# A change to a kernel

A Trainium2 kernel in raw Bass. Each change is traced through the code before it is run; then its result is given, and at the end why.

## The inputs

From the reference program:

~~~python
kernel_name = 'mk_sandwich_d1_jaxref_r8_95c36d'
~~~

The reference program's inputs, by name, type and shape:

~~~text
L0_attn_x: float32 [32, 256, 128]
L0_attn_W_in: float32 [3072, 128]
L0_attn_b_in: float32 [3072]
L0_attn_W_out: float32 [128, 1024]
L0_attn_b_out: float32 [128]
L0_ffn_ln1_w: float32 [128]
L0_ffn_ln1_b: float32 [128]
L0_ffn_in_proj_w: float32 [384, 128]
L0_ffn_in_proj_b: float32 [384]
L0_ffn_out_proj_w: float32 [128, 128]
L0_ffn_out_proj_b: float32 [128]
L0_ffn_ln2_w: float32 [128]
L0_ffn_ln2_b: float32 [128]
L0_ffn_router_w: float32 [8, 128]
L0_ffn_w1: float32 [8, 128, 256]
L0_ffn_w2: float32 [8, 256, 128]
~~~

## The kernel

This version passes the check below. Parts that the changes do not touch are left out, as marked.

~~~python
from contextlib import ExitStack
import numpy as np
import concourse.bass as bass
from concourse import mybir
ALU = mybir.AluOpType
ACT = mybir.ActivationFunctionType
AXIS_X = mybir.AxisListType.X
F32 = mybir.dt.float32
F32R = mybir.dt.float32r
BF16 = mybir.dt.bfloat16
ROWS, COLS, D = 32, 256, 128
HEADS, HEAD_DIM = 16, 64
HALF = HEAD_DIM // 2
QUADS, PAIRS = HEADS // 4, HEADS // 2
FEATS = HEADS * HEAD_DIM
# ... lines 16 to 20 left out
EXPERTS, TOP, FF = 8, 2, 256
CC = 16
TOK, CHUNKS = CC * ROWS, COLS // CC
CT = TOK // 128
BANKS = 4
HI, LO = 0, 1
Q_SIDE, K_SIDE = 0, 1
BLOCKS = ((0, 0, COLS), (1, COLS, 128))
KEYS = COLS + 128
class Row:
    def __init__(self, pair, k, total=ROWS):
        self.pair, self.k, self.total = pair, k, total
        self.parity = k % 2
        self.static = isinstance(pair, int)
    def __add__(self, n):
        return Row(self.pair, self.k + n, self.total)
    def number(self):
        return self.pair * 2 + self.k
    def exists(self):
        return not self.static or 0 <= self.number() < self.total
    def count(self, per_row, k):
        return self.pair * (2 * per_row) + (self.k * per_row + k)
    def count_of_parity(self, per_row, k):
        return self.pair * per_row + (self.k // 2 * per_row + k)
def wait(engine, semaphore, value):
    if isinstance(value, int) and value <= 0:
        return
    engine.wait_ge(semaphore, value)
# ... lines 49 to 52 left out
def attention_part(nc, x, w_qkv, w_out, bias_qk, bias_v, bias_out, turns, identity, masks, x1, second):
    ctx = ExitStack()
    with ctx:
        def sb(name, shape, dt=F32):
            return ctx.enter_context(nc.sbuf_tensor(name, shape, dt))
        def ps(name, shape, dt=F32):
            return ctx.enter_context(nc.psum_tensor(name, shape, dt))
        def sem(name):
            return ctx.enter_context(nc.semaphore(name))
        wqkv_sb = sb("wqkv_sb", [D, 3 * FEATS])
        w_hl = sb("w_hl", [D, 2, 3 * FEATS], F32R)
        wout_sb = sb("wout_sb", [128, PAIRS, D])
        bqk_sb = sb("bqk_sb", [128, 2 * PAIRS])
        bv_sb = sb("bv_sb", [128, PAIRS])
        bout_sb = sb("bout_sb", [1, D])
# ... lines 68 to 71 left out
        mask_sb = sb("mask_sb", [128, COLS])
# ... lines 73 to 75 left out
        x_res = [sb(f"x_res{i}", [128, TILES, D]) for i in range(2)]
        stat_in = sb("stat_in", [128, TILES, 6])
        mv_in = sb("mv_in", [128, TILES, 2])
# ... lines 79 to 85 stand in the diff
        qk = [sb(f"qk{i}", [128, 2, PAIRS, COLS]) for i in range(2)]
        v_sb = [sb(f"v_sb{i}", [128, TILES, FEATS]) for i in range(2)]
        neg_max = [sb(f"neg_max{i}", [128, 2, 2]) for i in range(4)]
# ... lines 89 to 92 left out
        heads_T = [sb(f"heads_T{i}", [128, PAIRS, COLS]) for i in range(2)]
# ... lines 94 to 100 left out
        turned_p = ps("turned_p", [128, 1024])
        heads_p = [turned_p[:, 512:512 + COLS], turned_p[:, 0:COLS]]
        qk_p = ps("qk_p", [128, 512])
        side_p = ps("side_p", [128, 512])
        w_loaded = [sem(f"w_loaded{i}") for i in range(3)]
        ident_loaded = sem("ident_loaded")
        first_loaded = sem("first_loaded")
        const_loaded = sem("const_loaded")
        const_act = sem("const_act")
# ... lines 110 to 115 stand in the diff
        x_loaded = [sem(f"x_loaded{i}") for i in range(2)]
        res_loaded = [sem(f"res_loaded{i}") for i in range(2)]
        x_stored = [sem(f"x_stored{i}") for i in range(2)]
        ln_stat = sem("ln_stat")
        ln_step = sem("ln_step")
# ... lines 121 to 127 stand in the diff
        swapped = [sem(f"swapped{i}") for i in range(4)]
        rotated = sem("rotated")
# ... lines 130 to 143 left out
        SIDE_JOB = ["v2", "v3", "out0", None, "out1", "xT", "v0", "v1"]
        SIDE_ROW = {"v2": 0, "v3": 0, "v0": 1, "v1": 1, "out0": -1, "out1": -1, "xT": 2}
# ... lines 146 to 151 stand in the diff
            return row.static and row.number() == ROWS - 1
        def out_bank(row, t):
            return qk_p if is_last(row) and t == 1 else side_p
        def wait_side_free(pe, b, place):
            n, at = place, b
            while True:
                n -= 1
                if n < 0:
                    n, at = n + PAIRS, at + -1
                job = SIDE_JOB[n]
                if job and side_row(job, at).exists():
                    row = side_row(job, at)
                    if job[0] == "v":
# ... lines 165 to 171 stand in the diff
            for b in range(-2, 4):
                run(Row(0, b))
            with engine.Fori(2, ROWS // 2 - 1) as pair:
# ... lines 175 to 180 left out
        def _(sp):
            def load_weights(part):
                of = slice(part * FEATS, (part + 1) * FEATS)
                sp.dma_start(wqkv_sb[:, of], w_qkv[:, of]).then_inc(w_loaded[part], 16)
            def load_x(row):
                wait(sp, ln_step, (row + -2).count(3, 3))
                sp.dma_start(x_in[row.parity][:, :, :], x[row.number()]).then_inc(x_loaded[row.parity], 16)
            def swap_halves(row, n):
                swap_when = ((turned, row.count(8, n + 1)), (rotated, row.count(8, n - 3)))
                if not row.static:
                    swap_when = [(semaphore, sp.to_reg(count)) for semaphore, count in swap_when]
                for semaphore, count in swap_when:
                    wait(sp, semaphore, count)
                for to in range(4):
                    of = to ^ 1
                    sp.dma_start(swapped_b[n % 4][32 * to:32 * to + 32, :, :],
                                 turned_ab[n % 4][32 * of:32 * of + 32, 1, :, :]).then_inc(swapped[n % 4], 16)
            def step(b):
                prev, old = b + -1, b + -2
                for n in range(PAIRS):
                    if n == 0 and (b + 2).exists():
                        load_x(b + 2)
# ... lines 203 to 215 stand in the diff
            steps(sp, step)
            for i in range(2):
                sp.wait_ge(x_stored[i], 16 * (ROWS // 2))
        @block.gpsimd
        def _(pool):
            def add_turned(row, n):
                j, side = divmod(n, 2)
                pool.wait_ge(swapped[n % 4], row.count(2 * 64, 64 * (n // 4 + 1)))
                pool.wait_ge(turned, row.count(8, n + 1))
# ... lines 225 to 235 stand in the diff
                pool.tensor_tensor(p[:, :, COLS:KEYS], p[:, :, COLS:KEYS],
                                   i[:, 1, :].unsqueeze(2).to_broadcast([128, 2, 128]), ALU.mult)
# ... lines 238 to 251 stand in the diff
            steps(pool, step)
        @block.scalar
        def _(act):
# ... lines 255 to 262 stand in the diff
                act.wait_ge(w_loaded[part], 16)
                act.activation(w_hl[:, HI, of], wqkv_sb[:, of], ACT.Copy).then_inc(w_hi, 1)
            def copy_bias():
                act.wait_ge(bias_ready, 1)
                for t in range(TILES):
                    act.activation(ball_sb[:, t, :], turned_p[:, 512:512 + D], ACT.Copy).then_inc(const_act, 1)
            def root(mean_var, out_log, out, done, row):
                act.activation(out_log[:, :], mean_var[:, :, 1], ACT.Ln, bias=eps_col[:, 0:1]).then_inc(done, 1)
                act.wait_ge(done, row.count(2, 1))
                act.activation(out[:, :], out_log[:, :], ACT.Exp, scale=-0.5).then_inc(done, 1)
            def copy_values(row, job):
                half, t = divmod(int(job[1]), 2)
                act.wait_ge(v_ready, row.count(4, int(job[1]) + 1))
                wait(act, heads_ready, (row + -2).count(PAIRS, PAIRS))
                act.activation(v_sb[row.parity][:, t, half * 512:half * 512 + 512], side_p[:, :],
                               ACT.Copy).then_inc(v_copied, 1)
            def copy_turned(row, u):
                act.wait_ge(probsT_ready, row.count(PAIRS, u + 1))
                wait(act, heads_ready, row.count(PAIRS, u - 1))
                act.activation(probs_T[u % 2][:, :], turned_p[:, 0:2 * KEYS], ACT.Copy).then_inc(probsT_copied, 1)
            def copy_heads(row, u):
                act.wait_ge(heads_ready, row.count(PAIRS, u + 1))
                wait(act, out_ready, (row + -2).count(2, 2))
                act.activation(heads_T[row.parity][:, u, :], heads_p[u % 2], ACT.Copy).then_inc(heads_done, 1)
            def exponentials(row, u, h):
                act.wait_ge(max_done, row.count(2 * PAIRS, 2 * u + h + 1))
                wait(act, probsT_ready, row.count(PAIRS, u - 3))
                for t, at, keys in BLOCKS:
                    last = act.activation(probs[u % 4][:, h, at:at + keys], scores[u % 2][:, h, at:at + keys], ACT.Exp, scale=-1.0,
                                          bias=neg_max[u % 4][:, t, h:h + 1], accum_out=sums[u % 4][:, t, h:h + 1])
# ... lines 293 to 295 left out
            def step(b):
                old, new = b + -2, b + 2
# ... lines 298 to 300 left out
                def empty_side(place):
                    job = SIDE_JOB[place]
                    if not job or not side_row(job, b).exists():
                        return
                    if job[0] == "v":
                        copy_values(side_row(job, b), job)
                    if job[0] == "x":
# ... lines 308 to 315 stand in the diff
                    if s == 0 and old.exists():
                        act.wait_ge(out_step, old.count(6, 4))
                        root(mv_out, ln_out, rstd_out, out_root, old)
                    if s == 1 and new.exists():
                        act.wait_ge(ln_step, new.count(3, 1))
                        root(mv_in, ln_in, rstd_in, ln_root, new)
                    ahead, u = unit(b, 2 * s, 2)
# ... lines 323 to 341 left out
        def _(dve):
            dve.memset(eps_col[:, :], EPS).then_inc(eps_made, 1)
            dve.memset(ones_row[:, :], 1.0)
            def split_low(part):
                of = slice(part * FEATS, (part + 1) * FEATS)
                dve.wait_ge(w_hi, part + 1)
                dve.tensor_tensor(w_hl[:, LO, of], wqkv_sb[:, of], w_hl[:, HI, of].bitcast(F32), ALU.subtract).then_inc(w_lo, 1)
            def wait_tables():
                dve.wait_ge(const_loaded, 16 * 4)
            def add_out_bias():
                dve.wait_ge(bv_product, 1)
                dve.tensor_tensor(bsum_sb[:, :], turned_p[0:1, 0:D], bout_sb[:, :], ALU.add).then_inc(bsum_made, 1)
            def normalise(row):
                dve.wait_ge(x_loaded[row.parity], row.count_of_parity(16, 16))
# ... lines 356 to 363 left out
            def normalise_end(row):
                xs = x_in[row.parity]
                dve.wait_ge(ln_root, row.count(2, 2))
                wait(dve, xT_ready, row.count(1, 0))
                for t in range(TILES):
# ... lines 369 to 374 stand in the diff
                wait(dve, swapped[n % 4], row.count(2 * 64, 64 * (n // 4)))
# ... lines 376 to 382 stand in the diff
            def maxima(row, u):
                dve.wait_ge(scores_ready, row.count(PAIRS, u + 1))
                wait(dve, exp_done, row.count(PAIRS, u - 3))
                for h in range(2):
                    for t, at, keys in BLOCKS:
                        s = scores[u % 2][:, h, at:at + keys]
                        last = dve.tensor_tensor_reduce(s, s, mask_sb[:, COLS - keys:COLS], -1.0, 3.0e38, ALU.add, ALU.min,
                                                        neg_max[u % 4][:, t, h:h + 1])
                    last.then_inc(max_done, 1)
            def invert_sums(row, u):
                dve.wait_ge(exp_done, row.count(PAIRS, u + 1))
                wait(dve, weighed, row.count(PAIRS, u - 3))
# ... lines 395 to 409 left out
            def finish_end(row):
# ... lines 411 to 416 left out
                dve.wait_ge(res_loaded[row.parity], row.count_of_parity(16, 16))
                wait(dve, x_stored[row.parity], row.count_of_parity(16, 0))
                dve.tensor_tensor(x_new[row.parity][:, :, :], att[:, :, :], x_res[row.parity][:, :, :],
                                  ALU.add).then_inc(out_step, 1)
            def step(b):
                nxt, prev, old, new = b + 1, b + -1, b + -2, b + 2
                if b.static and b.number() == -1:
                    dve.wait_ge(first_loaded, 16 * 2)
                    for part in range(2):
                        split_low(part)
                if b.static and b.number() == 0:
                    dve.wait_ge(const_act, 2)
                for s in range(STEPS):
                    row, u = unit(b, 2 * s, 2)
# ... lines 431 to 436 stand in the diff
                        turn(nxt, 2 * s)
                    if s == 0 and old.exists():
                        finish_end(old)
                    if s == 1 and new.exists():
                        normalise_end(new)
                    if s in (1, 2) and prev.exists():
# ... lines 443 to 454 stand in the diff
                if b.static and b.number() == -1:
                    add_out_bias()
            for number in range(-2, ROWS + 2):
                step(Row(0, number))
        @block.tensor
        def _(pe):
# ... lines 461 to 466 stand in the diff
                pe.wait_ge(bsum_made, 1)
                pe.matmul(turned_p[:, 512:512 + D], ones_row[:, :], bsum_sb[:, :], start=True, stop=True).then_inc(bias_ready, 1)
# ... lines 469 to 480 stand in the diff
            def out_product(row, t, pairs):
                pe.wait_ge(heads_done, row.count(PAIRS, pairs[-1] + 1))
                for p in pairs:
                    last = pe.matmul(out_bank(row, t)[:, 0:D], heads_T[row.parity][:, p, 128 * t:128 * t + 128],
                                     wout_sb[:, p, :], start=p == 0, stop=p == PAIRS - 1, skip_group_check=True)
                return last
            def side_job(job, row):
                if job[0] == "o":
                    out_product(row, int(job[3]), range(PAIRS)).then_inc(out_ready, 1)
                elif job[0] == "x":
                    pe.wait_ge(ln_step, row.count(3, 3))
                    for t in range(TILES):
# ... lines 493 to 504 stand in the diff
            def score(row, u):
                wait(pe, exp_done, row.count(PAIRS, u - 1))
                if u % 2 == 0:
                    pe.wait_ge(rotated, row.count(8, u + 2))
                q, k = qk[row.parity][:, Q_SIDE, u, :], qk[row.parity][:, K_SIDE, u, :]
                for t, at, keys in BLOCKS:
                    first = COLS - 128 if t == 0 else 0
                    for h in range(2):
                        of = slice(64 * h, 64 * h + 64)
# ... lines 514 to 516 left out
            def turn_probs(row, u):
                pe.wait_ge(weighed, row.count(PAIRS, u + 1))
                wait(pe, probsT_copied, row.count(PAIRS, u))
                wait(pe, heads_done, row.count(PAIRS, u - 1 + u % 2))
# ... lines 521 to 524 left out
            def weigh_values(row, u):
# ... lines 526 to 528 left out
                for t, first, of in ((0, 0, 0), (1, 128, 256)):
                    for h in range(2):
                        f = (2 * u + h) * HEAD_DIM
                        at = h * KEYS + of
                        last = pe.matmul(heads_p[u % 2][64 * h:64 * h + 64, first:COLS], v[:, t, f:f + HEAD_DIM],
                                         p[:, at:at + COLS - first], start=t == 0, stop=t == 1)
                last.then_inc(heads_ready, 1)
            def step(b):
                nxt = b + 1
                def side(place):
# ... lines 539 to 545 stand in the diff
                    if b.exists():
                        turn_probs(b, 2 * s)
                    ahead, u = unit(b, 2 * s, 2)
                    if ahead.exists():
                        score(ahead, u)
                        score(ahead, u + 1)
# ... lines 552 to 556 left out
                    if b.exists():
                        pe.wait_ge(probsT_copied, b.count(PAIRS, 2 * s + 1))
                    elif before.exists():
                        pe.wait_ge(probsT_copied, before.count(PAIRS, m + 1))
                    if before.exists():
                        weigh_values(before, m)
                    if s == 0 and is_last(before) and not b.exists():
                        for t in range(TILES):
                            out_product(before, t, range(PAIRS - 1, PAIRS)).then_inc(out_ready, 1)
                    if b.exists():
                        weigh_values(b, 2 * s)
                    if s == 0 and b.static and b.number() == -1:
                        pe.wait_ge(w_lo, 1)
# ... lines 570 to 572 left out
                    if ending:
                        pe.wait_ge(turned, b.count(8, 8))
# ... lines 575 to 580 left out
                    if s == 0 and b.static and b.number() == -1:
                        pe.wait_ge(w_lo, 2)
# ... lines 583 to 589 left out
class SecondWeights:
    def __init__(self, nc, ctx, ins):
        def sb(name, shape):
            return ctx.enter_context(nc.sbuf_tensor(name, shape, F32))
        self.ins = ins
        self.win_sb = sb("win_sb", [D, 3 * D])
        self.bin_sb = sb("bin_sb", [128, 3])
        self.wo2_sb = sb("wo2_sb", [D, D])
        self.bo2_sb = sb("bo2_sb", [128, D])
        self.ln_sb = sb("ln_sb", [128, 4])
        self.router_sb = sb("router_sb", [D, EXPERTS])
        self.w1_sb = sb("w1_sb", [D, EXPERTS, FF])
        self.w2_sb = sb("w2_sb", [128, EXPERTS, 2, D])
        self.id_sb = sb("id_sb", [128, 128])
        self.hm_sb = sb("hm_sb", [128, 2, 4])
# ... lines 605 to 617 stand in the diff
def second_part(nc, x1, out, weights):
    ctx = ExitStack()
    with ctx:
        def sb(name, shape, dt=F32):
            return ctx.enter_context(nc.sbuf_tensor(name, shape, dt))
        def ps(name, shape, dt=F32):
            return ctx.enter_context(nc.psum_tensor(name, shape, dt))
        def sem(name):
            return ctx.enter_context(nc.semaphore(name))
        win_sb, bin_sb, wo2_sb, bo2_sb, ln_sb = weights.win_sb, weights.bin_sb, weights.wo2_sb, weights.bo2_sb, weights.ln_sb
        router_sb, w1_sb, w2_sb, id_sb = weights.router_sb, weights.w1_sb, weights.w2_sb, weights.id_sb
        hm_sb, m32_f, tri_sb = weights.hm_sb, weights.m32_f, weights.tri_sb
# ... lines 630 to 655 left out
        oT = sb("oT", [D, TOK])
# ... lines 657 to 679 left out
        down = [ps(f"down{i}", [128, 512]) for i in range(2)]
        bank = [ps(f"bank{i}", [128, 512]) for i in range(BANKS)]
# ... lines 682 to 691 left out
        k_ready = sem("k_ready")
        q_spread = sem("q_spread")
        k_spread = sem("k_spread")
# ... lines 695 to 698 left out
        s_ready = sem("s_ready")
# ... lines 700 to 722 left out
        USES = [("s0", 0, s_less, 4, 1), ("s1", 0, s_less, 4, 2), ("t2", -1, hn2_copied, 1, 1),
# ... lines 724 to 726 left out
        BANK = {use[0]: i % BANKS for i, use in enumerate(USES)}
        def wait_bank(pe, name, i):
            n, at = [use[0] for use in USES].index(name), i
            while True:
                n -= 1
                if n < 0:
                    n, at = n + len(USES), at + -1
                before, offset, semaphore, per, event = USES[n]
                chunk = at + offset
                if BANK[before] == BANK[name] and chunk.exists():
                    return wait(pe, semaphore, chunk.count(per, event))
                if at.static and at.number() < -3:
                    return
        def steps(engine, run):
            for i in range(-1, 4):
                run(Row(0, i, CHUNKS))
            with engine.Fori(2, CHUNKS // 2 - 1) as pair:
                run(Row(pair, 0, CHUNKS))
                run(Row(pair, 1, CHUNKS))
            for i in range(CHUNKS - 2, CHUNKS + 2):
# ... lines 747 to 752 stand in the diff
        @block.sync
        def _(sp):
            def step(i):
                nxt, m, t = i + 1, i + -1, i + -2
                if nxt.exists():
                    wait(sp, ln1, (nxt + -2).count(4, 4))
                    sp.dma_start(xb[nxt.parity][:, :, :], x1_chunks[nxt.number()]).then_inc(xb_loaded[nxt.parity], 16)
                if m.exists():
                    wait(sp, ln3, (m + -2).count(4, 4))
                    sp.dma_start(xr[m.parity][:, :, :], x1_chunks[m.number()]).then_inc(xr_loaded[m.parity], 16)
                if t.exists():
                    sp.wait_ge(ln3, t.count(4, 4))
                    for c in range(4):
                        sp.dma_start(out_chunks[t.number(), c], fin[t.parity][32 * c:32 * c + 32, :, :]).then_inc(stored[t.parity], 16)
            steps(sp, step)
            for i in range(2):
                sp.wait_ge(stored[i], 64 * (CHUNKS // 2))
        @block.gpsimd
        def _(pool):
# ... lines 772 to 787 left out
            def step(i):
                nxt, m, t = i + 1, i + -1, i + -2
                if m.exists():
# ... lines 791 to 793 left out
                    pool.tensor_tensor(hn2_hl[:, LO, :], hn2T[:, :], hn2_hl[:, HI, :].bitcast(F32), ALU.subtract).then_inc(hn2_lo, 1)
# ... lines 795 to 797 left out
                if nxt.exists():
# ... lines 799 to 801 left out
                    pool.tensor_tensor(y0[nxt.parity][:, :, :], y0[nxt.parity][:, :, :],
                                       bo2_sb[:, :].unsqueeze(1).to_broadcast([128, CT, D]), ALU.add).then_inc(y0_biased, 1)
# ... lines 804 to 813 left out
        def _(act):
            act.wait_ge(c_made, 2)
            def gelu(m, e):
                for half in range(2):
                    act.wait_ge(up_ready, m.count(16, 2 * e + half + 1))
                    if half == 0:
# ... lines 820 to 827 stand in the diff
                for n in heads:
                    act.activation(to[:, :, n, :], bank[BANK[name]][:, :].rearrange("p (c s) -> p c s", c=CC),
                                   ACT.Identity, bias=bias_x[:, side, n:n + 1],
                                   scale=hm_sb[:, side, n:n + 1]).then_inc(done, 1)
            def copy_attended(i):
                act.wait_ge(o_ready, i.count(1, 1))
                wait(act, r_ready, i.count(1, 0))
                act.activation(oT[:, :], bank[BANK["o"]][:, :], ACT.Identity, bias=bin_sb[:, 2:3]).then_inc(o_copied, 1)
            def place_values(i, heads):
# ... lines 837 to 840 left out
                for n in heads:
                    of = slice(32 * n, 32 * n + 32)
                    act.activation(v_x[of, :, :].rearrange("p c (g n f) -> p n (c g) f", g=4, n=4)[:, n, :, :],
                                   v_T[of, :].rearrange("p (a f) -> p a f", f=HD2), ACT.Copy).then_inc(v_spread, 1)
            def step(i):
                nxt, m = i + 1, i + -1
                for k in range(8):
                    if k == 0 and m.exists():
# ... lines 849 to 855 stand in the diff
                    if k == 0 and i.exists():
                        wait(act, p_step, i.count(4, 0))
                        for half in range(2):
                            of = slice(half * CC // 2, (half + 1) * CC // 2)
                            act.wait_ge(s_less, i.count(4, 2 * half + 2))
                            act.activation(p_exp[:, of, :, :], s_sub[:, of, :, :], ACT.Exp, scale=HD2 ** -0.5).then_inc(p_ready, 1)
# ... lines 862 to 867 left out
                    if k == 5 and nxt.exists():
                        act.wait_ge(t1_ready, nxt.count(1, 1))
                        wait(act, v2_ready, nxt.count(1, 0))
                        act.activation(hnT[:, :], bank[BANK["t1"]][:, :], ACT.Identity, bias=ln_sb[:, 1:2],
# ... lines 872 to 878 stand in the diff
            weights.wait_loaded(dve)
            dve.tensor_copy(id_half[:, :], id_sb[:, :])
            dve.tensor_copy(m32_sb[:, :, :], m32_f[:, :, :])
            for side in range(2):
                last = dve.tensor_scalar(bias_x[:, side, :], hm_sb[:, side, :], bin_sb[:, side:side + 1], None, ALU.mult)
            last.then_inc(c_made, 1)
            dve.wait_ge(c_made, 2)
            def split_w1():
# ... lines 887 to 895 stand in the diff
                for t in range(CT):
                    last = dve.bn_stats(stats[:, t, :], src[:, t, :])
# ... lines 898 to 919 left out
            def router_math(m, part):
# ... lines 921 to 926 left out
                if part == 0:
                    dve.wait_ge(l_ready, m.count(1, 1))
                    then(dve.tensor_reduce(l_max[:, :], logits, AXIS_X, ALU.max))
                    dve.tensor_tensor(l_sub[:, :, :], logits, l_max[:, :].unsqueeze(2).to_broadcast([128, CT, EXPERTS]),
                                      ALU.subtract).then_inc(route, 1)
# ... lines 932 to 947 left out
            def less_maxima(i):
                wait(dve, p_ready, i.count(2, 0))
                for j in range(4):
                    s = bank[BANK[f"s{j}"]][:, :].rearrange("p (a b) -> p a b", b=ROWS)
                    to = smax[:, 4 * j:4 * j + 4, :].rearrange("p c g -> p (c g)")
                    dve.wait_ge(s_ready, i.count(4, j + 1))
                    dve.tensor_reduce(to, s, AXIS_X, ALU.max).then_inc(s_max, 1)
                    dve.wait_ge(s_max, i.count(4, j + 1))
                    dve.tensor_tensor(s_sub[:, 4 * j:4 * j + 4, :, :].rearrange("p c g t -> p (c g) t"), s,
                                      to.unsqueeze(2).to_broadcast([128, 16, ROWS]), ALU.subtract).then_inc(s_less, 1)
            def step(i):
                nxt, m, t = i + 1, i + -1, i + -2
                for k in range(8):
# ... lines 961 to 967 left out
                    if k == 0 and nxt.exists():
                        dve.wait_ge(xb_loaded[nxt.parity], nxt.count_of_parity(16, 16))
# ... lines 970 to 977 left out
                    if k == 1 and i.exists():
# ... lines 979 to 981 left out
                        dve.tensor_tensor(p_exp[:, :, :, :].rearrange("p c g t -> p (c g) t"),
                                          p_exp[:, :, :, :].rearrange("p c g t -> p (c g) t"),
                                          p_inv[:, :, :].rearrange("p c g -> p (c g)").unsqueeze(2).to_broadcast([128, CC * 4, ROWS]),
# ... lines 985 to 987 left out
                    if k == 3 and nxt.exists():
                        dve.wait_ge(ln1_root, nxt.count(4, 4))
                        wait(dve, t1_ready, nxt.count(1, 0))
# ... lines 991 to 1002 stand in the diff
                                      p_exp[:, :, :, :].rearrange("p c g t -> p (c g t)")).then_inc(p_step, 1)
                    if k == 4 and t.exists():
                        dve.wait_ge(gated, t.count(8, 8))
                        statistics(acc[t.parity], st3, mv3, ln3, t, 4, 1)
                    if k == 5 and t.exists():
                        dve.wait_ge(ln3_root, t.count(2, 2))
                        wait(dve, stored[t.parity], t.count_of_parity(64, 0))
                        normalise(acc[t.parity], mv3, root3[:, 1, :], fin[t.parity]).then_inc(ln3, 1)
                        dve.wait_ge(ln3, t.count(4, 3))
                        dve.wait_ge(xr_loaded[t.parity], t.count_of_parity(16, 16))
                        dve.tensor_tensor(fin[t.parity][:, :, :], fin[t.parity][:, :, :], xr[t.parity][:, :, :],
                                          ALU.add).then_inc(ln3, 1)
                    if k == 6 and i.exists():
                        dve.wait_ge(r_ready, i.count(1, 1))
# ... lines 1017 to 1023 stand in the diff
                    if k == 7 and i.exists():
# ... lines 1025 to 1030 stand in the diff
            weights.wait_loaded(pe)
            pe.wait_ge(c_made, 2)
            def first(m, e):
                if e == 0:
                    pe.wait_ge(hn2_hi, m.count(1, 1))
                    if m.static and m.number() == 0:
# ... lines 1037 to 1046 left out
            def second(m, e):
                pe.wait_ge(mid_ready, m.count(16, 2 * e + 2))
                wait(pe, gated, m.count(8, e - 1))
                for t in range(CT):
                    for half in range(2):
                        last = pe.matmul(down[e % 2][:, t * D:(t + 1) * D], mid[e % 2][:, half, 128 * t:128 * t + 128],
                                         w2_sb[:, e, half, :], start=half == 0, stop=half == 1)
# ... lines 1054 to 1062 stand in the diff
                    wait_bank(pe, f"s{j}", i)
                    b = bank[BANK[f"s{j}"]]
                    pe.matmul(b[:, :], id_half[:, :], m32_sb[:, :, :], start=True, stop=False, skip_group_check=True)
# ... lines 1066 to 1069 left out
                    last.then_inc(s_ready, 1)
            def attend(i):
                pe.wait_ge(p_step, i.count(4, 4))
                pe.wait_ge(v_spread, i.count(4, 4))
                for c in range(CC):
                    for g in range(4):
                        last = pe.matmul(bank[BANK["o"]][32 * g:32 * g + 32, ROWS * c:ROWS * c + ROWS],
                                         v_x[:, c, 32 * g:32 * g + 32], p_T[:, c, g, :], start=True, stop=True)
# ... lines 1078 to 1086 stand in the diff
                nxt, m, t = i + 1, i + -1, i + -2
                for k in range(8):
                    if k == 0:
                        if is_chunk(i, 1):
                            transposes("t2", z2, lambda: pe.wait_ge(ln2, m.count(4, 4)), t2_ready, m, i)
# ... lines 1092 to 1095 left out
                        if m.exists() and not is_chunk(i, 1):
                            transposes("t2", z2, lambda: pe.wait_ge(ln2, m.count(4, 4)), t2_ready, m, i)
# ... lines 1098 to 1110 left out
                    if k == 0 and i.exists():
                        wait_bank(pe, "v", i)
                        pe.matmul(bank[BANK["v"]][:, :], win_sb[:, 2 * D:3 * D], hnT[:, :], start=True, stop=True).then_inc(v2_ready, 1)
# ... lines 1114 to 1133 left out
def build(nc, ins, out):
    x1 = nc.dram_tensor("x1", (COLS, ROWS, D), F32, kind="Internal").ap()
    with ExitStack() as ctx:
        second = SecondWeights(nc, ctx, ins)
# ... lines 1138 to 1141 left out
def host_layouts(inputs):
# ... lines 1143 to 1149 left out
    turn = np.stack([np.concatenate([cos] * 2), np.concatenate([sin[:HALF], -sin[:HALF]] * 2)], 1)
    hidden = np.where(np.arange(128)[None, :] > np.arange(128)[:, None], np.float32(MASKED), np.float32(0))
    part = np.arange(128)
# ... lines 1153 to 1155 left out
    return {
# ... lines 1157 to 1167 left out
        "b_out2": np.tile(f["L0_ffn_out_proj_b"], (128, 1)),
# ... lines 1169 to 1174 left out
        "tri": np.tile(one_if(np.arange(EXPERTS)[None, :] < np.arange(EXPERTS)[:, None]), (128, 1, 1)),
        "masks": np.concatenate([0 * hidden, hidden], axis=1),
    }
def kernel(**inputs):
# ... lines 1179 to 1182 left out
    for name, a in host_layouts(inputs).items():
        arrays[f"in_{name}"] = np.ascontiguousarray(a)
        ins[name] = nc.dram_tensor(f"in_{name}", a.shape, F32, kind="ExternalInput").ap()
# ... lines 1186 to 1188 left out
~~~

## The check

Each version is built for the chip and then run in the instruction-level simulator with its race detector on. The run must end, and the outputs must be finite and agree with the reference within bounds. A version can fail by a data race, a semaphore race, a deadlock, NaN or inf, wrong values, a read of memory that it has not written, or a refusal by the build. The simulator fills memory that was never written with NaN and refuses most reads of bytes that still belong to an earlier tile.

## Change 1, to the kernel above

~~~diff
--- before.py
+++ after.py
@@ -79,7 +79,6 @@
         ln_in = sb("ln_in", [128, TILES])
         rstd_in = sb("rstd_in", [128, TILES])
         x_norm = sb("x_norm", [128, TILES, D])
-        x_T = sb("x_T", [D, COLS])
         x_hl = [sb(f"x_hl{i}", [D, 2, COLS], F32R) for i in range(2)]
         turned_ab = [sb(f"turned_ab{i}", [128, 2, 2, COLS]) for i in range(4)]
         swapped_b = [sb(f"swapped_b{i}", [128, 2, COLS]) for i in range(4)]
@@ -110,6 +109,7 @@
         eps_made = sem("eps_made")
         w_hi = sem("w_hi")
         w_lo = sem("w_lo")
+        w_lo_values = sem("w_lo_values")
         bias_ready = sem("bias_ready")
         bv_product = sem("bv_product")
         bsum_made = sem("bsum_made")
@@ -121,7 +121,6 @@
         ln_root = sem("ln_root")
         xT_ready = sem("xT_ready")
         x_hi = sem("x_hi")
-        x_copied = sem("x_copied")
         x_lo = sem("x_lo")
         qk_ready = sem("qk_ready")
         turned = sem("turned")
@@ -146,6 +145,10 @@
         STEPS = PAIRS // 2
         def unit(b, u, ahead):
             return b + (u + ahead) // PAIRS, (u + ahead) % PAIRS
+        def first_row(row):
+            return row.static and row.number() == 0
+        def projection_bank(row, n):
+            return turned_p[:, 0:512] if first_row(row) and n % 2 else qk_p[:, :]
         def side_row(job, b):
             return b + SIDE_ROW[job]
         def is_last(row):
@@ -165,7 +168,7 @@
                         return wait(pe, v_copied, row.count(4, int(job[1]) + 1))
                     if job[0] == "o":
                         return wait(pe, out_step, row.count(6, int(job[3]) + 1))
-                    return wait(pe, x_copied, row.count(1, 1))
+                    return wait(pe, x_lo, row.count(1, 1))
                 if at.static and at.number() < -3:
                     return
         def steps(engine, run):
@@ -203,13 +206,16 @@
                     if n == 0 and b.static and b.number() == -2:
                         for part in range(3):
                             load_weights(part)
-                    if n == 0 and b.static and b.number() == -1:
-                        second.load(sp)
+                        for dst, src in ((mask_sb[:, :], masks), (bv_sb[:, :], bias_v), (bout_sb[:, :], bias_out),
+                                         (wout_sb[:, :, :], w_out)):
+                            sp.dma_start(dst, src).then_inc(const_loaded, 16)
                     if n == 0 and prev.exists():
                         wait(sp, out_step, (prev + -2).count(6, 6))
                         sp.dma_start(x_res[prev.parity][:, :, :], x[prev.number()]).then_inc(res_loaded[prev.parity], 16)
                     if (b + 1).exists():
                         swap_halves(b + 1, n)
+                    if b.static and b.number() == 1 and n < 6:
+                        second.load(sp, n)
                     if n == 1 and old.exists():
                         wait(sp, out_step, old.count(6, 6))
                         sp.dma_start(x1[old.number()], x_new[old.parity][:, :, :]).then_inc(x_stored[old.parity], 16)
@@ -225,11 +231,6 @@
                 wait(pool, scores_ready, (row + -2).count(PAIRS, PAIRS))
                 pool.tensor_tensor(qk[row.parity][:, side, 2 * j:2 * j + 2, :], turned_ab[n % 4][:, 0, :, :],
                                    swapped_b[n % 4][:, :, :], ALU.add).then_inc(rotated, 1)
-            def low_half_x(row):
-                pool.wait_ge(x_hi, row.count(1, 1))
-                pool.wait_ge(x_copied, row.count(1, 1))
-                pool.tensor_tensor(x_hl[row.parity][:, LO, :], x_T[:, :], x_hl[row.parity][:, HI, :].bitcast(F32),
-                                   ALU.subtract).then_inc(x_lo, 1)
             def weigh(row, u):
                 pool.wait_ge(inv_done, row.count(PAIRS, u + 1))
                 p, i = probs[u % 4], inv[u % 4]
@@ -238,14 +239,18 @@
                 for h in range(2):
                     last = pool.tensor_scalar(p[:, h, 0:COLS], p[:, h, 0:COLS], i[:, 0, h:h + 1], 1.0, ALU.mult, ALU.mult)
                 last.then_inc(weighed, 1)
+            def split_low_values():
+                of = slice(2 * FEATS, 3 * FEATS)
+                pool.wait_ge(w_hi, 3)
+                pool.tensor_tensor(w_hl[:, LO, of], wqkv_sb[:, of], w_hl[:, HI, of].bitcast(F32), ALU.subtract).then_inc(w_lo_values, 1)
             def step(b):
+                if b.static and b.number() == -1:
+                    split_low_values()
                 for s in range(STEPS):
                     for ahead, back in ((1, -2), (2, -1)):
                         row, u = unit(b, 2 * s, ahead)
                         if row.exists():
                             weigh(row, u)
-                        if s == 3 and ahead == 1 and (b + 2).exists():
-                            low_half_x(b + 2)
                         row, n = unit(b, 2 * s, back)
                         if (row + 1).exists():
                             add_turned(row + 1, n)
@@ -255,8 +260,6 @@
             act.dma_start(ident[:, :], identity).then_inc(ident_loaded, 16)
             for dst, src in ((bqk_sb[:, :], bias_qk), (turn_sb[:, :, :, :], turns)):
                 act.dma_start(dst, src).then_inc(first_loaded, 16)
-            for dst, src in ((mask_sb[:, :], masks), (bv_sb[:, :], bias_v), (bout_sb[:, :], bias_out), (wout_sb[:, :, :], w_out)):
-                act.dma_start(dst, src).then_inc(const_loaded, 16)
             act.preload_act_table_set("natural_log_exp_and_others")
             def split_high(part):
                 of = slice(part * FEATS, (part + 1) * FEATS)
@@ -308,8 +311,6 @@
                         act.wait_ge(xT_ready, new.count(1, 1))
                         wait(act, v_ready, (new + -1).count(4, 0))
                         act.activation(x_hl[new.parity][:, HI, :], side_p[:, 0:COLS], ACT.Copy).then_inc(x_hi, 1)
-                        wait(act, x_lo, new.count(1, 0))
-                        act.activation(x_T[:, :], side_p[:, 0:COLS], ACT.Copy).then_inc(x_copied, 1)
                 for s in range(STEPS):
                     if b.exists():
                         copy_turned(b, 2 * s)
@@ -369,6 +370,10 @@
                     last = dve.tensor_scalar(x_norm[:, t, :], xs[:, t, :], mv_in[:, t, 0:1], rstd_in[:, t:t + 1],
                                              ALU.subtract, ALU.mult)
                     last.then_inc(ln_step, 1)
+            def low_half_x(row):
+                dve.wait_ge(x_hi, row.count(1, 1))
+                dve.tensor_tensor(x_hl[row.parity][:, LO, :], side_p[:, 0:COLS],
+                                  x_hl[row.parity][:, HI, :].bitcast(F32), ALU.subtract).then_inc(x_lo, 1)
             def turn(row, n):
                 j, side = divmod(n, 2)
                 dve.wait_ge(qk_ready, row.count(8, n + 1))
@@ -376,7 +381,7 @@
                 wait(dve, rotated, row.count(8, n - 3))
                 for c in range(2):
                     col = side * PAIRS + 2 * j + c
-                    part = qk_p[:, c * COLS:(c + 1) * COLS].unsqueeze(1).to_broadcast([128, 2, COLS])
+                    part = projection_bank(row, n)[:, c * COLS:(c + 1) * COLS].unsqueeze(1).to_broadcast([128, 2, COLS])
                     last = dve.scalar_tensor_tensor(out=turned_ab[n % 4][:, :, c, :], in0=part, scalar=bqk_sb[:, col:col + 1],
                                                     in1=turn_sb[:, side, :, :], op0=ALU.add, op1=ALU.mult)
                 last.then_inc(turned, 1)
@@ -431,6 +436,8 @@
                     if row.exists():
                         maxima(row, u)
                         maxima(row, u + 1)
+                    if s == 3 and new.exists():
+                        low_half_x(new)
                     if row.exists():
                         invert_sums(row, u)
                     if nxt.exists():
@@ -443,12 +450,11 @@
                         add_bias(prev, s - 1)
                     if s == 3 and prev.exists():
                         finish(prev)
+                    if nxt.exists():
+                        turn(nxt, 2 * s + 1)
                     if row.exists():
                         invert_sums(row, u + 1)
-                    if nxt.exists():
-                        turn(nxt, 2 * s + 1)
                     if s == 0 and b.static and b.number() == -1:
-                        split_low(2)
                         wait_tables()
                     if s == 0 and new.exists():
                         normalise(new)
@@ -461,6 +467,7 @@
             pe.wait_ge(ident_loaded, 16)
             def sum_bias():
                 pe.wait_ge(const_loaded, 16 * 4)
+                pe.wait_ge(turned, PAIRS)
                 for p in range(PAIRS):
                     last = pe.matmul(turned_p[0:1, 0:D], bv_sb[:, p:p + 1], wout_sb[:, p, :], start=p == 0, stop=p == PAIRS - 1)
                 last.then_inc(bv_product, 1)
@@ -469,12 +476,13 @@
             TERMS = ((HI, HI), (LO, HI), (HI, LO))
             def project_qk(row, n):
                 j, side = divmod(n, 2)
-                wait(pe, turned, row.count(8, n))
+                bank = projection_bank(row, n)
+                wait(pe, turned, row.count(8, n - 1 if first_row(row) else n))
                 pe.wait_ge(x_lo, row.count(1, 1))
                 for c in range(2):
                     at = side * FEATS + (2 * j + c) * 128
                     for i, (of_w, of_x) in enumerate(TERMS):
-                        last = pe.matmul(qk_p[:, c * COLS:(c + 1) * COLS], w_hl[:, of_w, at:at + 128],
+                        last = pe.matmul(bank[:, c * COLS:(c + 1) * COLS], w_hl[:, of_w, at:at + 128],
                                          x_hl[row.parity][:, of_x, :], start=c == 0 and i == 0, stop=c == 1 and i == 2,
                                          skip_group_check=True)
                 last.then_inc(qk_ready, 1)
@@ -493,12 +501,10 @@
                         last = pe.transpose(side_p[:, 128 * t:128 * t + 128], x_norm[:, t, :], ident[:, :])
                     last.then_inc(xT_ready, 1)
                 else:
-                    pe.wait_ge(x_hi, row.count(1, 1))
+                    pe.wait_ge(x_lo, row.count(1, 1))
                     half, t = divmod(int(job[1]), 2)
                     at = 2 * FEATS + 512 * half
                     for i, (of_w, of_x) in enumerate(TERMS):
-                        if job == "v0" and of_x == LO:
-                            pe.wait_ge(x_lo, row.count(1, 1))
                         last = pe.matmul(side_p[:, :], x_hl[row.parity][:, of_x, 128 * t:128 * t + 128], w_hl[:, of_w, at:at + 512],
                                          start=i == 0, stop=i == 2)
                     last.then_inc(v_ready, 1)
@@ -539,7 +545,7 @@
                     job = SIDE_JOB[place]
                     if job and side_row(job, b).exists() and not (job[0] == "o" and is_last(side_row(job, b))):
                         if job == "v0" and b.static and b.number() == -1:
-                            pe.wait_ge(w_lo, 3)
+                            pe.wait_ge(w_lo_values, 1)
                         wait_side_free(pe, b, place)
                         side_job(job, side_row(job, b))
                 for s in range(STEPS):
@@ -605,13 +611,13 @@
         self.m32_f = sb("m32_f", [128, 16, ROWS])
         self.tri_sb = sb("tri_sb", [128, EXPERTS, EXPERTS])
         self.loaded = ctx.enter_context(nc.semaphore("second_loaded"))
-    def load(self, engine):
+    def load(self, engine, part):
         n = self.ins
         for dst, src in ((self.id_sb[:, :], n["identity"]), (self.m32_f[:, :, :], n["mask32"]), (self.hm_sb[:, :, :], n["head_masks"]),
-                         (self.bin_sb[:, :], n["b_in2"]), (self.ln_sb[:, :], n["ln_cols"]), (self.win_sb[:, :], n["w_in2"]),
-                         (self.bo2_sb[:, :], n["b_out2"]), (self.wo2_sb[:, :], n["w_out2"]),
-                         (self.router_sb[:, :], n["router"]), (self.tri_sb[:, :, :], n["tri"]), (self.w1_sb[:, :, :], n["w1"]),
-                         (self.w2_sb[:, :, :, :], n["w2"])):
+                         (self.bin_sb[:, :], n["b_in2"]), (self.w1_sb[:, :, :], n["w1"]), (self.ln_sb[:, :], n["ln_cols"]),
+                         (self.win_sb[:, :], n["w_in2"]), (self.bo2_sb[:, :], n["b_out2"]),
+                         (self.wo2_sb[:, :], n["w_out2"]), (self.router_sb[:, :], n["router"]),
+                         (self.w2_sb[:, :, :, :], n["w2"]), (self.tri_sb[:, :, :], n["tri"]))[2 * part:2 * part + 2]:
             engine.dma_start(dst, src).then_inc(self.loaded, 16)
     def wait_loaded(self, engine):
         engine.wait_ge(self.loaded, 16 * 12)
@@ -747,6 +753,12 @@
                 run(Row(0, i, CHUNKS))
         def is_chunk(row, number):
             return row.static and row.number() == number
+        def early_chunk(row):
+            return is_chunk(row, 0) or is_chunk(row, 1)
+        def place(name, row):
+            if is_chunk(row, 0) and name in ("r", "t2"):
+                return down[("r", "t2").index(name)]
+            return bank[BANK[name]]
         x1_chunks = x1.rearrange("c s d -> (c s) d").rearrange("(i t p) d -> i p t d", p=128, t=CT)
         out_chunks = out.rearrange("s (i t c) d -> i c s t d", t=CT, c=4)
         block = ctx.enter_context(nc.Block())
@@ -820,8 +832,6 @@
                         wait(act, down_ready, m.count(8, e - 1))
                     act.activation(mid[e % 2][:, half, :], up[half][:, :], ACT.Gelu).then_inc(mid_ready, 1)
             def spread(row, side, heads):
-                if side == 1 and is_chunk(row, 0):
-                    return
                 name, ready, to, done = (("q", q_ready, q_x, q_spread), ("k", k_ready, k_x, k_spread))[side]
                 act.wait_ge(ready, row.count(1, 1))
                 wait(act, s_ready, row.count(4, 0))
@@ -849,7 +859,7 @@
                         act.wait_ge(t2_ready, m.count(1, 1))
                         wait(act, up_ready, m.count(16, 0))
                         for to, done in ((hn2_hl[:, HI, :], hn2_hi), (hn2T[:, :], hn2_copied)):
-                            act.activation(to, bank[BANK["t2"]][:, :], ACT.Identity, bias=ln_sb[:, 3:4],
+                            act.activation(to, place("t2", m)[:, :], ACT.Identity, bias=ln_sb[:, 3:4],
                                            scale=ln_sb[:, 2:3]).then_inc(done, 1)
                     if k == (5 if is_chunk(i, 0) else 6) and i.exists():
                         copy_attended(i)
@@ -872,7 +882,8 @@
                                        scale=ln_sb[:, 0:1]).then_inc(hn_copied, 1)
                     if k in (5, 6) and nxt.exists():
                         for side, heads in {5: ((0, (0, 1, 2)),), 6: ((0, (3,)), (1, (0, 1, 2)))}[k]:
-                            spread(nxt, side, heads)
+                            if not (side == 1 and early_chunk(nxt)):
+                                spread(nxt, side, heads)
             steps(act, step)
         @block.vector
         def _(dve):
@@ -887,9 +898,10 @@
                 dve.tensor_copy(w1_hl[:, HI, :, :], w1_sb[:, :, :]).then_inc(w1_split, 1)
                 dve.wait_ge(w1_split, 1)
                 dve.tensor_tensor(w1_hl[:, LO, :, :], w1_sb[:, :, :], w1_hl[:, HI, :, :].bitcast(F32), ALU.subtract).then_inc(w1_split, 1)
-            def spread_first_keys():
-                dve.wait_ge(k_ready, 1)
-                for n in range(4):
+            def spread_keys(row):
+                dve.wait_ge(k_ready, row.count(1, 1))
+                wait(dve, s_ready, row.count(4, 0))
+                for n in range(3):
                     dve.tensor_scalar(k_x[:, :, n, :], bank[BANK["k"]][:, :].rearrange("p (c s) -> p c s", c=CC),
                                       hm_sb[:, 1, n:n + 1], bias_x[:, 1, n:n + 1], ALU.mult, ALU.add).then_inc(k_spread, 1)
             def statistics(src, stats, mean_var, done, row, per, first):
@@ -991,12 +1003,13 @@
                         normalise(xb[nxt.parity], mv1, root1[:, 4, :], z1).then_inc(ln1, 1)
                         normalise(xb[nxt.parity], mv1, root1[:, 3, :], y0[nxt.parity]).then_inc(ln1, 1)
                         if is_chunk(nxt, 0):
-                            spread_first_keys()
                             split_w1()
-                    if k == 2 and i.exists():
+                            spread_keys(nxt)
+                    if k == (0 if is_chunk(i, 0) else 2) and i.exists():
                         dve.wait_ge(v2_ready, i.count(1, 1))
                         wait(dve, v_spread, i.count(4, 0))
                         dve.transpose(v_T[:, :], bank[BANK["v"]][:, :]).then_inc(v_turned, 1)
+                    if k == 2 and i.exists():
                         dve.wait_ge(p_step, i.count(4, 3))
                         wait(dve, o_ready, i.count(1, 0))
                         dve.transpose(p_T[:, :, :, :].rearrange("p c g t -> p (c g t)"),
@@ -1017,7 +1030,7 @@
                         dve.wait_ge(y0_biased, i.count(1, 1))
                         wait(dve, ln3, (i + -2).count(4, 3))
                         a = acc[i.parity]
-                        dve.tensor_tensor(a[:, :, :], bank[BANK["r"]][:, :].rearrange("p (t d) -> p t d", t=CT),
+                        dve.tensor_tensor(a[:, :, :], place("r", i)[:, :].rearrange("p (t d) -> p t d", t=CT),
                                           y0[i.parity][:, :, :], ALU.add).then_inc(ln2, 1)
                         dve.wait_ge(ln2, i.count(4, 1))
                         statistics(a, st2, mv2, ln2, i, 4, 2)
@@ -1025,6 +1038,8 @@
                         dve.wait_ge(ln2_root, i.count(2, 2))
                         wait(dve, t2_ready, i.count(1, 0))
                         normalise(acc[i.parity], mv2, root2[:, 1, :], z2).then_inc(ln2, 1)
+                        if is_chunk(nxt, 1):
+                            spread_keys(nxt)
             steps(dve, step)
         @block.tensor
         def _(pe):
@@ -1054,9 +1069,10 @@
                 last.then_inc(down_ready, 1)
             def transposes(name, src, ready, done, row, i):
                 ready()
-                wait_bank(pe, name, i)
+                if not (name == "t2" and is_chunk(row, 0)):
+                    wait_bank(pe, name, i)
                 for t in range(CT):
-                    last = pe.transpose(bank[BANK[name]][:, t * 128:(t + 1) * 128], src[:, t, :], id_sb[:, :])
+                    last = pe.transpose(place(name, row)[:, t * 128:(t + 1) * 128], src[:, t, :], id_sb[:, :])
                 last.then_inc(done, 1)
             def score(i, banks):
                 for j in banks:
@@ -1078,9 +1094,10 @@
                 last.then_inc(o_ready, 1)
             def project_attended(i):
                 pe.wait_ge(o_copied, i.count(1, 1))
-                wait_bank(pe, "r", i)
+                if not is_chunk(i, 0):
+                    wait_bank(pe, "r", i)
                 for n in range(CT):
-                    last = pe.matmul(bank[BANK["r"]][:, n * D:(n + 1) * D], oT[:, 128 * n:128 * n + 128], wo2_sb[:, :],
+                    last = pe.matmul(place("r", i)[:, n * D:(n + 1) * D], oT[:, 128 * n:128 * n + 128], wo2_sb[:, :],
                                      start=True, stop=True)
                 last.then_inc(r_ready, 1)
             def step(i):
~~~

### Trace

1. Hunks in order.
 - `x_T` and `x_copied` go; `w_lo_values` is added.
 - `projection_bank` sends row 0's odd `n` to `turned_p[:, 0:512]`. The side-bank wait for xT becomes `x_lo`.
 - The four constant loads move from the act queue to sp, step -2. `second.load` is cut into six parts at step 1.
 - `low_half_x` moves from pool to dve and reads `side_p`. Pool gains `split_low_values`.
 - On dve, `turn(nxt, 2 * s + 1)` now precedes `invert_sums(row, u + 1)`, and `split_low(2)` goes.
 - PE: `sum_bias` waits `turned` 8, `project_qk` uses two banks for row 0, v jobs wait `x_lo`, and v0 waits `w_lo_values`.
 - Second part: chunk 0's r and t2 go to `down[0]` and `down[1]`; keys of chunks 0 and 1 are spread on dve for heads 0 to 2; chunk 0's v transpose moves to k == 0.

2. Are the load counts intact? The constant loop sits under `n == 0 and ... b.number() == -2`, so it runs once: 4 x 16 = 64, matching `16 * 4`. `mask_sb` is first read by `maxima(0, 0)` at dve step -1, s = 3, after `wait_tables()` at s = 0. `second.load(sp, n)` for n = 0..5 takes slices [0:2] to [10:12]. The tuple holds id, m32, hm, bin, w1, ln, win, bo2, wo2, router, w2, tri = 12, so 192 is met. `steps` runs b = -2..3 statically, so b = 1 is static once.

3. Weight split of the values. Pool waits `w_hi` 3, writes `w_hl[:, LO, 2048:3072]` and raises `w_lo_values` to 1. PE waits on that before v0 of row 0, the first value product. The printed remaining `w_lo` waits are 1 and 2, which `split_low(0)` and `split_low(1)` supply. All operands are in SBUF, so GpSimd may take them. Could the pool's wait hold up act? Act's first need of pool work is `exponentials(0, 0, h)` through scores, in step -1 at s = 3. The call of `split_high(2)` is left out. Formerly dve waited on the same count at s = 0 before finishing its loop, so act has to reach it without the later dve work, and nothing printed makes it need the pool.

4. `low_half_x` on dve: one input in PSUM, one in SBUF, which is legal. It waits `x_hi` row + 1. PE cannot overwrite `side_p` until `wait_side_free` sees `x_lo`. The LO half of row b + 2 replaces that of row b: act's `x_hi` came after `wait(act, v_ready, (new + -1).count(4, 0))`, i.e. 4(b+1), hence after every v product of row b and, PE being in order, after its qk products. Act's next write of HI in that slot follows v products that waited `x_lo`. No unordered pair remains here.

5. Can that placement deadlock? At s = 3 dve first runs `maxima(b+1, 0)` and `(b+1, 1)`. PE issues both scores before the lines left out in that s, and the printed loop starts with `turn_probs` and scores, so v0 (place 6), which waits `x_lo`, comes later. `turn_probs(b, 6)` needs weighed 7 of row b, inverted by dve at s = 2. First trip: b = -2, `low_half_x(0)` needs only xT of row 0, normalised at s = 0 and 1. Last: b = 29 handles row 31. Row 1 at b = -1 waits `x_hi` 2, and act's v_ready wait there is 0. No cycle appears.

6. Two-bank projection of row 0. n = 0 and 1 skip the wait on turned; n = 2 waits turned 1 (turn 0 read qk_p); n = 3 waits turned 2 (turn 1 read turned_p); n = 7 waits 6. Row 1, n = 0 waits 8. Each wait covers the last reader of its bank. `start` clears the chosen bank once, and c = 1 overwrites disjoint columns.

7. Who else uses turned_p bank 0? `sum_bias` writes [0:1, 0:128] after `turned` 8. Could PE reach it before `project_qk(0, 7)`? The next line of the same function is `pe.wait_ge(bsum_made, 1)`, and dve makes that in `add_out_bias()` after all turns of step -1. A placement before project 7 would already have hung. `turn_probs(0, 0)` is another writer: weighed(0, 0) depends on an inversion issued before turn(0, 7), so weighed alone does not protect the bank. The completed `sum_bias`, with its turned 8 and bsum waits, does if it stands before step 0; the call is left out, but dve step 0 demands `const_act` 2, so the bias must finish early.

8. Swapped dve order. `turn(nxt, 2s+1)` needs qk_ready 2s+2 and rotated 2s-2. Pool reaches add_turned(2s-3) after weigh(b, 2s), whose inversion belongs to the s - 1 pass. PE needs weighed up to 2s+1 at most. invert(2s+3), now later, is needed only in the next s. No circular wait.

9. `down` banks for chunk 0. r in `down[0]` is read by dve before ln2 1; t2 waits ln2 4, and `second(0, 0)` follows t2's data through the hidden half and gelu. t2 in `down[1]` is read by act twice before its gelus. `second(0, 1)` waits mid_ready 4 from the same strict FIFO, and pool's low half also consumes `hn2T`. Neither bank has a user before chunk 0.

10. Skipping `wait_bank` for these two weakens the chain for the next user of `bank[BANK["r"]]` and of t2's bank: it waits on ln2 or `hn2_copied` without r or t2 having waited for the predecessor. Scores require q_spread and k_spread, and q/k require hn_copied, which cover likely predecessors. The rest of `USES` is left out, so this cannot be fully closed.

11. Key counts. `spread_keys` gives 3 of 4. The `side == 1` guard left `spread` and now covers only the k in (5, 6) loop, whose keys are heads 0..2 also. Head 3 comes from a call left out, and it now runs for chunk 0 too: 3 + 1 = 4. Chunk 1's increments wait s_ready 4, after PE took k_spread 4. If act takes head 3, it may read the k bank while dve reads it. The PSUM page of the Trainium skill counts read against read between engines as a collision. No printed line orders them, but the engine and place of head 3 are unseen.

12. The v transpose of chunk 0 at dve k = 0 waits v2_ready 1, and PE issues v at its k = 0. v_T has no earlier reader. `spread_keys(1)` at k = 7 follows dve's ln2 1 and 4, and the dve events that PE's k(1) waits for all come earlier on dve. k_x overwrite is guarded by s_ready 4.

13. Weighing up: every printed wait closes. The riskiest new access is row 0's odd projection in turned_p, closed by `pe.wait_ge(turned, PAIRS)`. What is left open is the shared read of the k bank and the weakened bank chain. The forecast is a pass.

Verdict before the run: it passes the check (chance of passing: 75 in 100).

### Result

The version failed with a data race.

~~~text
PsumBankConflict: PSUM bank conflict (core 0): Activation READ(bank2) and the earlier DVE READ(bank2) both use PSUM bank 6, partitions 0-31, and nothing orders them: the earlier instruction is DVE instruction #3358 and engine Activation is only synchronized with DVE instructions through #3349.
Prior Instruction I-10300 : DVE TensorScalarPtr out=[dt.float32@k_x_set+64:[[2048, 128], [128, 16], [1, 32]]] in=[dt.float32@bank2_set:[[512, 128], [1, 512]], dt.float32@hm_sb_set+6:[[8, 128], [1, 1]], dt.float32@bias_x_set+6:[[8, 128], [1, 1]]] op0=AluOpType.mult reverse0=False op1=AluOpType.add reverse1=False apply_transpose=False is_tensor_scalar_addr=False is_scalar_tensor_tensor=False is_tensor_tensor_scan=False negate_second_output=False  update:S[k_spread]++1
Current Instruction I-9556 : ACT Activation wait:S[k_ready]>=1 out=[dt.float32@k_x_set+96:[[2048, 128], [128, 16], [1, 32]]] in=[dt.float32@bank2_set:[[512, 128], [1, 512]], dt.float32@bias_x_set+7:[[8, 128], [1, 1]], dt.float32@hm_sb_set+7:[[8, 128], [1, 1]], 0] func=ActivationFunctionType.Identity  update:S[k_spread]++1
~~~

## Trying a fix

Step 11 found it: I-10300 is head 2 of `spread_keys` (`k_x_set+64`), I-9556 is Activation's head 3 (`k_x_set+96`). Both read `bank2` after `k_ready` 1. One reader must remain: DVE takes all four early-chunk heads, and `spread` returns there, as it formerly did for chunk 0.

~~~diff
--- before.py
+++ after.py
@@ -833,4 +833,6 @@
                     act.activation(mid[e % 2][:, half, :], up[half][:, :], ACT.Gelu).then_inc(mid_ready, 1)
             def spread(row, side, heads):
+                if side == 1 and early_chunk(row):
+                    return
                 name, ready, to, done = (("q", q_ready, q_x, q_spread), ("k", k_ready, k_x, k_spread))[side]
                 act.wait_ge(ready, row.count(1, 1))
@@ -883,6 +885,5 @@
                     if k in (5, 6) and nxt.exists():
                         for side, heads in {5: ((0, (0, 1, 2)),), 6: ((0, (3,)), (1, (0, 1, 2)))}[k]:
-                            if not (side == 1 and early_chunk(nxt)):
-                                spread(nxt, side, heads)
+                            spread(nxt, side, heads)
             steps(act, step)
         @block.vector
@@ -902,5 +903,5 @@
                 dve.wait_ge(k_ready, row.count(1, 1))
                 wait(dve, s_ready, row.count(4, 0))
-                for n in range(3):
+                for n in range(4):
                     dve.tensor_scalar(k_x[:, :, n, :], bank[BANK["k"]][:, :].rearrange("p (c s) -> p c s", c=CC),
                                       hm_sb[:, 1, n:n + 1], bias_x[:, 1, n:n + 1], ALU.mult, ALU.add).then_inc(k_spread, 1)
~~~

For chunks 0 and 1 only DVE reads the k bank, and `k_spread` still gains 4 each. Chunk 1's increments wait `s_ready` 4; Activation resumes at chunk 2 behind `s_ready` 8. No wait is added, and DVE's fourth `k_spread` increment follows its third behind the same waits, so no new cycle. The unseen head-3 call likely goes through `spread`, since the old guard stopped it. What remains is a hidden second fault, chiefly the weakened bank chain of step 10. A pass is likely. Chance of passing: 85 in 100.

The patched version passed the check.

The run confirms that one engine spreading all four early key heads passes; nothing ran on a chip. The patch cures the fault and gives up Activation's share for chunks 0 and 1. "One reader must remain" is too strong: a wait on `k_spread` before head 3 could order the reads, untried. "only DVE reads the k bank" holds for keys: `t2` shares `bank2`. The route of the head-3 call was a guess at left-out lines.

## Why change 1 failed

The rule, from the Trainium skill's PSUM page: two engines may not access one PSUM bank and 32-partition quadrant unordered, reads against reads included. Before the change, `spread` itself returned for side 1 of chunk 0, wherever it was called. On a chip overlapping reads do harm: the page reports `PSUM_COLLISION` on 20/20 executes for ScalarE read with VectorE read, mostly with wrong data. This kernel on a chip: not run.

The trace in hindsight. Step 11 went wrong in how it ended. It named the pair: "If act takes head 3, it may read the k bank while dve reads it", then left it at "the engine and place of head 3 are unseen". Step 13 kept "the shared read of the k bank" among what is left open, yet it called row 0's odd projection the riskiest new access and forecast a pass. Step 11's "No printed line orders them" should have weighed more.

The printed code narrowed it enough. `spread_first_keys` supplied four key heads with four `k_spread` increments, `spread_keys` supplies three, and the guard was taken out of `spread`, so any other call of it runs for chunks 0 and 1. Inside it the waits are `act.wait_ge(ready, row.count(1, 1))` and `wait(act, s_ready, row.count(4, 0))`; neither follows a DVE read of the same chunk's keys. Only an unprinted ordering could have helped, such as an Activation wait, before the unseen call, on a DVE event that follows the reads of `spread_keys`, and no reason for one was printed.

The weakened bank chain left open in step 10 stands unchanged in the patched version, so it was no fault under this check.

To carry over. When a change divides the reads of one PSUM bank, in the same 32-partition quadrant, between ScalarE and VectorE, find a semaphore that orders one engine's reads after the other's; a shared wait on the producer is not enough. When a guard moves from a function to one caller, count which work the other callers now do.
